# Moving the per-head sum of squares of the attention output from VectorE to ScalarE's accumulator output

A Trainium2 kernel in raw Bass, reviewed for correctness before it was run.

## The reference

~~~python
import numpy as np
import jax
import jax.numpy as jnp
def _softmax(x, axis=-1):
    return jax.nn.softmax(x, axis=axis)
def _gelu(x):
    return jax.nn.gelu(x, approximate=True)
def _silu(x):
    return jax.nn.silu(x)
def _sigmoid(x):
    return jax.nn.sigmoid(x)
def _layernorm(x, axis=-1, eps=1e-05):
    m = jnp.mean(x, axis=axis, keepdims=True)
    v = jnp.var(x, axis=axis, keepdims=True)
    return (x - m) / jnp.sqrt(v + eps)
def _scatter_add(tgt, idx, src, axis=0):
    return tgt.at[idx].add(src)
def _segment_sum(src, seg, n):
    return jax.ops.segment_sum(src, seg, n)
kernel_name = 'mk_prb_d1_jaxref_r8_897815'
def setup_inputs(seed: int=0):
    np.random.seed(seed)
    _w = jnp.asarray
    def _L0_attn_setup():
        import jax, jax.numpy as jnp
        import numpy as np
        H = 16
        DK = 128
        DV = 128
        M = 64
        EPS = 1e-05
        CLAMP = 32.0
        ROPE_BASE = 10000.0
        def _rope(x, cos, sin):
            x1, x2 = jnp.split(x, 2, axis=-1)
            return jnp.concatenate([x1 * cos - x2 * sin, x2 * cos + x1 * sin], axis=-1)
        key = jax.random.key(seed)
        ks = jax.random.split(key, 9)
        B, T, D = (1, 256, 256)
        sc = 0.02
        return {'hidden_states': jax.random.normal(ks[0], (B, T, D), jnp.float32), 'Wq': jax.random.normal(ks[1], (H * DK, D), jnp.float32) * sc, 'Wk': jax.random.normal(ks[2], (H * DK, D), jnp.float32) * sc, 'Wv': jax.random.normal(ks[3], (H * DV, D), jnp.float32) * sc, 'Wg': jax.random.normal(ks[4], (H * DV, D), jnp.float32) * sc, 'Wo': jax.random.normal(ks[5], (D, H * DV), jnp.float32) * sc, 'Ws1': jax.random.normal(ks[6], (16, D), jnp.float32) * sc, 'Ws2': jax.random.normal(ks[7], (H * M, 16), jnp.float32) * sc, 'bs2': jnp.zeros((H * M,), jnp.float32), 'g_norm_weight': jnp.ones((DV,), jnp.float32)}
    _L0_attn_in = _L0_attn_setup()
    def _L0_ffn_setup():
        import jax, jax.numpy as jnp
        import numpy as np
        BLOCK_SIZE = 32
        HIDDEN_SIZE = 256
        MLP_DIM = 2048
        NVFP4_LUT = jnp.array([0.0, 0.5, 1.0, 1.5, 2.0, 3.0, 4.0, 6.0, 0.0, -0.5, -1.0, -1.5, -2.0, -3.0, -4.0, -6.0], dtype=jnp.float32)
        def dequant_nvfp4(W_packed, scales, block=BLOCK_SIZE):
            N = W_packed.shape[0]
            low = W_packed & 15
            high = W_packed >> 4 & 15
            idx = jnp.stack([low, high], axis=-1).reshape(N, -1)
            vals = NVFP4_LUT[idx]
            K = vals.shape[1]
            vals = vals.reshape(N, K // block, block) * scales[:, :, None]
            return vals.reshape(N, K)
        key = jax.random.key(seed)
        ks = jax.random.split(key, 7)
        x = jax.random.normal(ks[0], (4, 32, HIDDEN_SIZE), dtype=jnp.float32)
        gate_W_packed = jax.random.randint(ks[1], (MLP_DIM, HIDDEN_SIZE // 2), 0, 32, dtype=jnp.int32)
        gate_scales = jax.random.uniform(ks[2], (MLP_DIM, HIDDEN_SIZE // BLOCK_SIZE), dtype=jnp.float32) * 0.1 + 0.001
        up_W_packed = jax.random.randint(ks[3], (MLP_DIM, HIDDEN_SIZE // 2), 0, 32, dtype=jnp.int32)
        up_scales = jax.random.uniform(ks[4], (MLP_DIM, HIDDEN_SIZE // BLOCK_SIZE), dtype=jnp.float32) * 0.1 + 0.001
        down_W_packed = jax.random.randint(ks[5], (HIDDEN_SIZE, MLP_DIM // 2), 0, 32, dtype=jnp.int32)
        down_scales = jax.random.uniform(ks[6], (HIDDEN_SIZE, MLP_DIM // BLOCK_SIZE), dtype=jnp.float32) * 0.1 + 0.001
        return {'x': x, 'gate_W_packed': gate_W_packed, 'gate_scales': gate_scales, 'up_W_packed': up_W_packed, 'up_scales': up_scales, 'down_W_packed': down_W_packed, 'down_scales': down_scales}
    _L0_ffn_in = _L0_ffn_setup()
    _d = {'L0_attn_hidden_states': _L0_attn_in['hidden_states'], 'L0_attn_Wq': _L0_attn_in['Wq'], 'L0_attn_Wk': _L0_attn_in['Wk'], 'L0_attn_Wv': _L0_attn_in['Wv'], 'L0_attn_Wg': _L0_attn_in['Wg'], 'L0_attn_Wo': _L0_attn_in['Wo'], 'L0_attn_Ws1': _L0_attn_in['Ws1'], 'L0_attn_Ws2': _L0_attn_in['Ws2'], 'L0_attn_bs2': _L0_attn_in['bs2'], 'L0_attn_g_norm_weight': _L0_attn_in['g_norm_weight'], 'L0_ffn_gate_W_packed': _L0_ffn_in['gate_W_packed'], 'L0_ffn_gate_scales': _L0_ffn_in['gate_scales'], 'L0_ffn_up_W_packed': _L0_ffn_in['up_W_packed'], 'L0_ffn_up_scales': _L0_ffn_in['up_scales'], 'L0_ffn_down_W_packed': _L0_ffn_in['down_W_packed'], 'L0_ffn_down_scales': _L0_ffn_in['down_scales']}
    _x0 = _d['L0_attn_hidden_states']
    _d['L0_attn_hidden_states'] = jax.random.normal(jax.random.fold_in(jax.random.key(seed), 1), (8, 256, 256), dtype=_x0.dtype)
    del _x0
    return _d
def reference(L0_attn_hidden_states, L0_attn_Wq, L0_attn_Wk, L0_attn_Wv, L0_attn_Wg, L0_attn_Wo, L0_attn_Ws1, L0_attn_Ws2, L0_attn_bs2, L0_attn_g_norm_weight, L0_ffn_gate_W_packed, L0_ffn_gate_scales, L0_ffn_up_W_packed, L0_ffn_up_scales, L0_ffn_down_W_packed, L0_ffn_down_scales):
    def _L0_attn_ref(hidden_states, Wq, Wk, Wv, Wg, Wo, Ws1, Ws2, bs2, g_norm_weight):
        import jax, jax.numpy as jnp
        import numpy as np
        H = 16
        DK = 128
        DV = 128
        M = 64
        EPS = 1e-05
        CLAMP = 32.0
        ROPE_BASE = 10000.0
        def _rope(x, cos, sin):
            x1, x2 = jnp.split(x, 2, axis=-1)
            return jnp.concatenate([x1 * cos - x2 * sin, x2 * cos + x1 * sin], axis=-1)
        B, T, D = hidden_states.shape
        hs = hidden_states
        q = (hs @ Wq.T).reshape(B, T, H, DK)
        k = (hs @ Wk.T).reshape(B, T, H, DK)
        pos = jnp.arange(T, dtype=jnp.float32)
        inv_freq = 1.0 / ROPE_BASE ** (jnp.arange(0, DK, 2, dtype=jnp.float32) / DK)
        ang = pos[:, None] * inv_freq[None, :]
        cos = jnp.cos(ang)[None, :, None, :]
        sin = jnp.sin(ang)[None, :, None, :]
        q = _rope(q, cos, sin).transpose(0, 2, 1, 3)
        k = _rope(k, cos, sin).transpose(0, 2, 1, 3)
        v = (hs @ Wv.T).reshape(B, T, H, DV).transpose(0, 2, 1, 3)
        s = hs @ Ws1.T @ Ws2.T + bs2
        s = jnp.clip(s, -CLAMP, CLAMP).reshape(B, T, H, M).transpose(0, 2, 1, 3)
        z = jax.lax.cumlogsumexp(s, axis=2)
        es = jnp.exp(s)
        enz = jnp.exp(-z)
        scale = DK ** (-0.5)
        mask = jnp.tril(jnp.ones((T, T), dtype=bool))
        A = jnp.einsum('bhtd,bhjd->bhtj', q, k) * scale
        A = jnp.where(mask, A, 0.0)
        ok = enz * jnp.einsum('bhtj,bhjm->bhtm', A, es)
        qv = jax.nn.softmax(ok, axis=-1)
        W2 = jnp.einsum('bhtm,bhjm->bhtj', qv * enz, es)
        W2 = jnp.where(mask, W2, 0.0)
        o = jnp.einsum('bhtj,bhjd->bhtd', W2, v)
        o = o.transpose(0, 2, 1, 3)
        g = (hs @ Wg.T).reshape(B, T, H, DV)
        o_n = o * jax.lax.rsqrt(jnp.mean(o * o, axis=-1, keepdims=True) + EPS) * g_norm_weight
        o_g = o_n * (g * jax.nn.sigmoid(g))
        return o_g.reshape(B, T, H * DV) @ Wo.T
    def _L0_ffn_ref(x, gate_W_packed, gate_scales, up_W_packed, up_scales, down_W_packed, down_scales):
        import jax, jax.numpy as jnp
        import numpy as np
        BLOCK_SIZE = 32
        HIDDEN_SIZE = 256
        MLP_DIM = 2048
        NVFP4_LUT = jnp.array([0.0, 0.5, 1.0, 1.5, 2.0, 3.0, 4.0, 6.0, 0.0, -0.5, -1.0, -1.5, -2.0, -3.0, -4.0, -6.0], dtype=jnp.float32)
        def dequant_nvfp4(W_packed, scales, block=BLOCK_SIZE):
            N = W_packed.shape[0]
            low = W_packed & 15
            high = W_packed >> 4 & 15
            idx = jnp.stack([low, high], axis=-1).reshape(N, -1)
            vals = NVFP4_LUT[idx]
            K = vals.shape[1]
            vals = vals.reshape(N, K // block, block) * scales[:, :, None]
            return vals.reshape(N, K)
        B, S, H = x.shape
        xt = x.reshape(B * S, H)
        Wg = dequant_nvfp4(gate_W_packed, gate_scales)
        Wu = dequant_nvfp4(up_W_packed, up_scales)
        Wd = dequant_nvfp4(down_W_packed, down_scales)
        gate = jnp.einsum('th,nh->tn', xt, Wg)
        up = jnp.einsum('th,nh->tn', xt, Wu)
        gelu = jnp.tanh(0.7978845608028654 * (gate + 0.044715 * gate ** 3)) * gate * 0.5 + gate * 0.5
        inter = gelu * up
        out = jnp.einsum('tn,hn->th', inter, Wd)
        return out.reshape(B, S, H)
    x = L0_attn_hidden_states
    xn = _layernorm(x, axis=-1)
    x = x + _L0_attn_ref(xn, L0_attn_Wq, L0_attn_Wk, L0_attn_Wv, L0_attn_Wg, L0_attn_Wo, L0_attn_Ws1, L0_attn_Ws2, L0_attn_bs2, L0_attn_g_norm_weight) + _L0_ffn_ref(xn, L0_ffn_gate_W_packed, L0_ffn_gate_scales, L0_ffn_up_W_packed, L0_ffn_up_scales, L0_ffn_down_W_packed, L0_ffn_down_scales)
    return x
_drawn_inputs = setup_inputs
def setup_inputs(seed=0):
    import zlib
    import numpy as np
    out = dict(_drawn_inputs(seed))
    spreads = {'L0_attn_bs2': (0.0, 0.8), 'L0_attn_g_norm_weight': (1.0, 0.6)}
    factors = {'L0_attn_Wq': 8.0,
     'L0_attn_Wk': 8.0,
     'L0_attn_Wv': 5.463,
     'L0_attn_Wg': 5.522,
     'L0_attn_Wo': 5.464,
     'L0_attn_Ws1': 8.0,
     'L0_attn_Ws2': 8.0}
    for name, (base, spread) in spreads.items():
        noise = np.random.default_rng([zlib.crc32(name.encode()), seed]).standard_normal(out[name].shape)
        drawn = base * np.exp(spread * noise) if base else spread * noise
        out[name] = jnp.asarray(drawn.astype(out[name].dtype))
    for name, factor in factors.items():
        out[name] = (out[name] * factor).astype(out[name].dtype)
    return out
~~~

## The kernel before

This version passed the check below.

Parts that the change does not touch are left out, as marked.

~~~python
from contextlib import ExitStack
import numpy as np
import concourse.bass as bass
from concourse import mybir
F32 = mybir.dt.float32
F32R = mybir.dt.float32r
F16 = mybir.dt.float16
I32 = mybir.dt.int32
ALU = mybir.AluOpType
ACT = mybir.ActivationFunctionType
AX_X = mybir.AxisListType.X
P = 128
B, T, D = 8, 256, 256
H, DK, DV, M = 16, 128, 128, 64
RANK = 16
MLP = 2048
HP = H // 2
BP = B // 2
TOK = 2 * T
KT = D // P
NT = TOK // P
NF = MLP // HP
EPS = 1e-5
CLAMP = 32.0
SCALE = DK ** -0.5
GELU_A, GELU_C = 0.044715, 0.7978845608028654
STEPS = HP * BP
GROUP = 32
SLOT_K = 3 * GROUP
WARM = 24
W_VG, W_QK, W_GU, W_OD = range(4)
def build(nc, x, w_qkvg, w_packed, w_scaled, w_slot, w_slot1, g_norm, rope_tab, out):
    with ExitStack() as ctx:
        def sb(name, shape, dt=F32):
            return ctx.enter_context(nc.sbuf_tensor(name, shape, dt))
        def sem(name):
            return ctx.enter_context(nc.semaphore(name))
# ... lines 38 to 66 left out
        G = [sb(f"G{i}", [P, NT * 256]) for i in range(2)]
        th = [sb(f"th{i}", [P, 256]) for i in range(2)]
        At = [sb(f"At{i}", [P, 3, P]) for i in range(4)]
        Wt = [sb(f"Wt{i}", [P, 2, P]) for i in range(4)]
        state = sb("state", [P, 2, DV])
        sm = sb("sm", [P, TOK])
        qe = sb("qe", [P, TOK])
        osq = sb("osq", [P, TOK])
        og = sb("og", [P, NT * 256])
        ogT = [[sb(f"ogT_{s}{h}", [P, TOK], F32R) for h in range(2)] for s in ("hi", "lo")]
# ... lines 77 to 82 left out
        rs2 = sb("rs2", [P, 8])
        ms = sb("ms", [P, 8])
        msn = sb("msn", [P, 8])
        mse = sb("mse", [P, 8])
# ... lines 87 to 91 left out
        bank = [ctx.enter_context(nc.psum_tensor(f"bank{i}", [P, 512], F32)) for i in range(8)]
# ... lines 93 to 105 left out
        scales_set, out_w, gn_half = sem("scales_set"), sem("out_w"), sem("gn_half")
        A_off, state_off, v_ready, gtanh, p_ready, osq_done = (
            sem("A_off"), sem("state_off"), sem("v_ready"), sem("gtanh"), sem("p_ready"), sem("osq_done"))
        ogT_hi, ff_sq, ff_tanh, inter_hi = sem("ogT_hi"), sem("ff_sq"), sem("ff_tanh"), sem("inter_hi")
        swapped, es_ready, J_ready, w_hi = sem("swapped"), sem("es_ready"), sem("J_ready"), sem("w_hi")
        xh_done, h1_done, ws1_hi = sem("xh_done"), sem("h1_done"), sem("ws1_hi")
        A_diag, W_diag, G_ready, okz_done, mx_done = (
            sem("A_diag"), sem("W_diag"), sem("G_ready"), sem("okz_done"), sem("mx_done"))
        rs_done, rs2_done, ms_done, msn_done, mse_done, scal_done = (
            sem("rs_done"), sem("rs2_done"), sem("ms_done"), sem("msn_done"),
            sem("mse_done"), sem("scal_done"))
        og_done, ogT_lo, acc_done, qe_ready = sem("og_done"), sem("ogT_lo"), sem("acc_done"), sem("qe_ready")
# ... lines 118 to 135 left out
        xn = [og[:, :].rearrange("p (n d) -> p n d", n=NT), G[1][:, :].rearrange("p (n d) -> p n d", n=NT),
              xb[:, :, :], xb[:, :, :]]
        ws1 = osq[:, 0:KT * P].rearrange("p (k n) -> p k n", k=KT)
        xhl = (xh, xl)
        def wait(eng, s, value):
            if not isinstance(value, int) or value > 0:
                eng.wait_ge(s, value)
        def tokens(bp, tile=None):
            return slice(bp * TOK, (bp + 1) * TOK) if tile is None else slice(
                bp * TOK + tile * P, bp * TOK + (tile + 1) * P)
        def weight_bank(st, i):
            return pj[i] if st == STEPS - 1 and i > 1 else sc[i % 2]
        def last_bank(h, part):
            return (sc, rg)[part][h]
# ... lines 150 to 159 left out
        def _(sp):
# ... lines 161 to 187 left out
            for b in range(2):
                rows = slice((BP - 1) * NT + 2 * b, (BP - 1) * NT + 2 * b + 2)
                sp.wait_ge(acc_done, 2 * STEPS - 1 + b)
                sp.dma_start(out_rows[:, rows, :], acc[:, rows, :]).then_inc(out_sent, 16)
            sp.wait_ge(out_sent, 16 * (BP + 1))
        @block.tensor
        def _(pe):
# ... lines 195 to 239 left out
            def slot_reads(st):
                pe.wait_ge(A_off, 4 * st + 4)
                pe.wait_ge(J_ready, st + 1)
                for b in range(2):
                    c = b * T
                    halves = [(rg[0][h * M:(h + 1) * M, :], At[2 * h + b], slice(h * M, (h + 1) * M)) for h in range(2)]
                    for dst, a, m in halves:
                        pe.matmul(dst[:, c:c + T], esJ[:, 2 * b, m], a[:, 0:2, :].rearrange("p n t -> p (n t)"),
# ... lines 248 to 258 left out
            def slot_weights(st, bp, b):
                t0 = b * T
                pair = [(weight_bank(st, 2 * b + h), slice(h * M, (h + 1) * M)) for h in range(2)]
                for tt in range(2):
                    t = slice(t0 + tt * P, t0 + (tt + 1) * P)
                    for dst, g in pair:
                        mm = pe.matmul(dst[:, tt * P:(tt + 1) * P], esT[bp % 2][g, t], qe[g, t], start=True, stop=True)
                mm.then_inc(W_full, 2)
            def slot_states(st, bp):
                pe.wait_ge(v_ready, 4 * st + 4)
                for b in range(2):
                    for h in range(2):
                        m = slice(h * M, (h + 1) * M)
                        mm = pe.matmul(sc[1][m, b * DV:(b + 1) * DV], esJ[:, 2 * b, m],
                                       vS[bp % 2][:, 2 * b, h * DV:(h + 1) * DV], start=True, stop=True)
                mm.then_inc(state_full, 1)
            def carried(st, last):
# ... lines 276 to 278 left out
                for b in range(2):
                    t = slice(b * T + P, (b + 1) * T)
                    for h in range(2):
                        g = slice(h * M, (h + 1) * M)
                        pe.matmul(rg[h][:, (2 * b + 1) * DV:(2 * b + 2) * DV], qe[g, t], state[g, b, :],
                                  start=b == 0, stop=False)
            def values(st, bp, h):
                pe.wait_ge(W_diag, 4 * st + 3 + h)
                for i in range(NT):
                    mm = pe.matmul(rg[h][:, i * DV:(i + 1) * DV], Wt[i // 2 * 2 + h][:, i % 2, :],
                                   vS[bp % 2][:, i, h * DV:(h + 1) * DV], start=False, stop=i == NT - 1)
                mm.then_inc(o_full, 1)
            def gated_transpose(done):
                for h in range(2):
                    pe.wait_ge(og_done, 2 * done - 1 + h)
                    for i in range(NT):
                        mm = pe.transpose(rg[h][:, i * P:(i + 1) * P],
                                          og[:, i * 256 + h * DV:i * 256 + (h + 1) * DV], ident[:, :])
                    mm.then_inc(ogT_full, 1)
            def outputs(done, b, hp, free_okz):
# ... lines 299 to 305 left out
                for tt in range(2):
                    cols = slice((2 * b + tt) * P, (2 * b + tt + 1) * P)
                    for s in range(4):
                        src = ogT if s < 2 else inter
# ... lines 310 to 313 left out
            def last_transpose(h):
                pe.wait_ge(og_done, 2 * STEPS - 1 + h)
                for i in range(NT):
                    mm = pe.transpose(last_bank(h, i // 2)[:, i % 2 * P:(i % 2 + 1) * P],
                                      og[:, i * 256 + h * DV:i * 256 + (h + 1) * DV], ident[:, :])
                    if i % 2 == 1:
                        mm.then_inc(ogT_full, 1)
            def last_outputs(i, units):
                cols = slice(i * P, (i + 1) * P)
                for s in units:
                    src = ogT if s < 2 else inter
# ... lines 325 to 365 left out
            def stage(hp, bp, first, last):
# ... lines 367 to 452 left out
                if last:
                    pe.wait_ge(inter_done, 2 * STEPS)
                else:
                    pe.wait_ge(W_diag, 4 * st + 2)
                slot_weights(st, bp, 1)
                carried(st, last)
                if last:
                    pe.wait_ge(inter_lo, 2 * STEPS)
                    last_outputs(0, (2, 3))
                    last_outputs(1, (2, 3))
# ... lines 463 to 474 left out
        def _(act):
# ... lines 476 to 496 left out
                act.activation(scaled[:, 0:512], scaled[:, 0:512], ACT.Copy, scale=2.0 ** 14)
                act.activation(scaled[:, 512:768], scaled[:, 512:768], ACT.Copy, scale=2.0 ** 13).then_inc(scales_set, 1)
            def prepare_out(hp):
                act.wait_ge(w_lo, 4 * hp + W_QK + 1)
                act.activation(od_raw[:, 0:512], scaled[:, 768:1280], ACT.Copy, scale=gn[:, 0:1]).then_inc(out_w, 1)
            def split_slot(hp):
                wait(act, S_full, BP * hp)
                act.wait_ge(ws2_in, 16 * hp + 16)
                act.activation(ws2[:, :], ws2_raw[:, :], ACT.Copy).then_inc(ws2_hi, 1)
            def copy_v(n, par, i):
                act.wait_ge(vg_full, 4 * n + i + 1)
                if i == 0:
                    wait(act, o_full, 2 * (n - 1))
                act.activation(vS[par][:, i, :], pj[i][:, 0:256], ACT.Copy).then_inc(v_ready, 1)
                wait(act, G_ready, 4 * n + i - 1)
                act.activation(th[i % 2][:, :], pj[i][:, 256:512], ACT.Tanh, scale=0.5).then_inc(gtanh, 1)
            def swap_halves(n, i):
                act.wait_ge(qk_full, 4 * n + i + 1)
                wait(act, roped, 4 * n + i - 1)
                act.activation(xs[i % 2][0:64, :], pj[i][64:128, :], ACT.Copy)
                act.activation(xs[i % 2][64:128, :], pj[i][0:64, :], ACT.Copy).then_inc(swapped, 1)
            def slot_exp(n, par):
                act.wait_ge(clip_done, n + 1)
                act.activation(esT[par][:, :], esT[par][:, :], ACT.Exp).then_inc(es_ready, 1)
            def copy_J(n, src):
                act.wait_ge(E_full, n + 1)
                wait(act, ok_full, n)
                act.activation(esJ[:, :, :].rearrange("p n m -> p (n m)"), src, ACT.Copy).then_inc(J_ready, 1)
            def softmax_exp(st):
                act.wait_ge(mx_done, st + 1)
                wait(act, pT_full, st)
                wait(act, rs_done, st)
                src = sc[1]
                for g in range(8):
                    c = slice(g * M, (g + 1) * M)
                    ins = act.activation(sm[:, c], src[:, c], ACT.Exp, bias=mx[:, g:g + 1], accum_out=ssum[:, g:g + 1])
                ins.then_inc(p_ready, 1)
            def off_diagonal(st, i):
                act.wait_ge(A_diag, 4 * st + i + 1)
                act.activation(At[i][:, 1, :], sc[i % 2][:, P:2 * P], ACT.Copy, scale=SCALE).then_inc(A_off, 1)
            def copy_state(st):
                act.wait_ge(state_full, st + 1)
                act.activation(state[:, :, :].rearrange("p b d -> p (b d)"), sc[1][:, 0:2 * DV],
                               ACT.Copy).then_inc(state_off, 1)
            def square_o(st, h):
                act.wait_ge(o_full, 2 * st + h + 1)
                wait(act, ms_done, 2 * st + h)
                act.activation(osq[:, :], rg[h][:, :], ACT.Square).then_inc(osq_done, 1)
            def gated_hi(done, h):
                act.wait_ge(ogT_full, 2 * (done - 1) + h + 1)
                wait(act, out_full, 2 * (done - 1))
                act.activation(ogT[0][h][:, :], rg[h][:, :], ACT.Copy).then_inc(ogT_hi, 1)
            def gate_square(st, e):
                act.wait_ge(ffn_full, 4 * st + 2 * e + 1)
                wait(act, inter_done, 2 * (st - 1) + e + 1)
                act.activation(ffa[e][:, :], pj[2 * e][:, :], ACT.Square,
                               scale=GELU_A ** 0.5).then_inc(ff_sq, 1)
            def gate_tanh(st, e):
                act.wait_ge(ff_arg, 2 * st + e + 1)
                act.activation(ffb[e][:, :], ffb[e][:, :], ACT.Tanh, scale=GELU_C).then_inc(ff_tanh, 1)
            def hidden_hi(st, e):
                act.wait_ge(inter_done, 2 * st + e + 1)
                wait(act, out_full, 2 * st)
                act.activation(inter[0][e][:, :], ffb[e][:, :], ACT.Copy).then_inc(inter_hi, 1)
            def x_hi(bp, k, src):
                act.wait_ge(xT_full, KT * bp + k + 1)
                act.activation(xh[:, k, tokens(bp)], src[:, :], ACT.Copy).then_inc(xh_done, 1)
            def inner_copy(bp, src):
                act.wait_ge(h1_full, bp + 1)
                for g in range(2):
                    rows = slice(g * GROUP, g * GROUP + RANK)
                    act.activation(h1[rows, bp, :], src[rows, :], ACT.Copy).then_inc(h1_done, 1)
            act.wait_ge(raw0_in, 16)
            act.activation(wvg[0][:, 0, :], raw_k[:, 0, 512:1024], ACT.Copy).then_inc(vg0_hi, 1)
            act.activation(wvg[0][:, 1, :], raw_k[:, 1, 512:1024], ACT.Copy).then_inc(w_hi, 1)
            x_hi(0, 0, rg[0])
            x_hi(0, 1, rg[1])
            split_hi(0, W_QK)
            act.wait_ge(ws1_in, 16)
            for k in range(KT):
                ins = act.activation(ws1_s[0][:, k, :], ws1[:, k, :], ACT.Copy)
            ins.then_inc(ws1_hi, 1)
            prepare_scales(0)
            copy_v(0, 0, 0)
            copy_v(0, 0, 1)
            split_slot(0)
            copy_v(0, 0, 2)
            copy_v(0, 0, 3)
            split_hi(0, W_GU)
            swap_halves(0, 0)
            act.wait_ge(const_set, 4)
            inner_copy(0, rg[0])
            swap_halves(0, 1)
            x_hi(1, 0, rg[1])
# ... lines 591 to 640 left out
                    hidden_hi(st, 1)
                softmax_exp(st)
                if not last:
                    copy_v(st + 1, npar, 2)
                    copy_v(st + 1, npar, 3)
                    hidden_hi(st, 0)
                    hidden_hi(st, 1)
                if not last:
                    swap_halves(st + 1, 0)
                if prep:
                    inner_copy(prep, sc[0])
                if not last:
                    swap_halves(st + 1, 1)
                    copy_J(st + 1, rg[1][:, :])
                if bp == 3 and more:
                    split_hi(hp + 1, W_GU)
                if bp == 2 and more:
                    split_slot(hp + 1)
                if not last:
                    swap_halves(st + 1, 2)
                if not last:
                    swap_halves(st + 1, 3)
                square_o(st, 0)
                square_o(st, 1)
            each_stage(act, stage)
            for h in range(2):
                for p in range(2):
                    act.wait_ge(ogT_full, 2 * (STEPS - 1) + 2 * h + p + 1)
                    act.activation(ogT[0][h][:, p * 256:(p + 1) * 256], last_bank(h, p)[:, 0:256],
                                   ACT.Copy).then_inc(last_hi, 1)
        @block.vector
        def _(dve):
            cos = rope[:, 0, :].unsqueeze(1).to_broadcast([P, 2, T])
            sin = rope[:, 1, :].unsqueeze(1).to_broadcast([P, 2, T])
            def two(ap):
                return ap.rearrange("p (b t) -> p b t", b=2)
            def score_diagonal(st, i):
                dve.wait_ge(A_full, 4 * st + i + 1)
                wait(dve, ok_full, st)
                src = sc[i % 2][:, 0:3 * P].rearrange("p (n t) -> p n t", n=3)
                dve.tensor_tensor(At[i][:, 0:3:2, :], src[:, 0:3:2, :], mask_a[:, :, :], ALU.mult).then_inc(A_diag, 1)
            def weight_diagonal(st, i):
                dve.wait_ge(W_full, 4 * st + i + 1)
                wait(dve, o_full, 2 * st)
                src = weight_bank(st, i)[:, 0:2 * P].rearrange("p (n t) -> p n t", n=2)
                dve.tensor_tensor(Wt[i][:, :, :], src, mask_w[:, :, :], ALU.mult).then_inc(W_diag, 1)
            def sum_squares(st, h):
                dve.wait_ge(osq_done, 2 * st + h + 1)
                wait(dve, msn_done, st)
                dve.tensor_reduce(ms[:, h:8:2], osq[:, :].rearrange("p (g d) -> p g d", g=4),
                                  AX_X, ALU.add).then_inc(ms_done, 1)
            def norm_arg(done):
                dve.wait_ge(ms_done, 2 * done)
                dve.wait_ge(rs2_done, done)
                wait(dve, mse_done, done - 1)
                dve.tensor_tensor(msn[:, :], ms[:, :], rs2[:, :], ALU.mult).then_inc(msn_done, 1)
                dve.wait_ge(msn_done, done)
                wait(dve, pow_done, done - 1)
                dve.tensor_scalar(mse[:, :], msn[:, :], 1.0 / DV, EPS, ALU.mult, ALU.add).then_inc(mse_done, 1)
            def gate_scale(done):
                dve.wait_ge(pow_done, done)
                wait(dve, og_done, 2 * (done - 1))
                dve.tensor_tensor(scal[:, :], rstd[:, :], rs[:, :], ALU.mult).then_inc(scal_done, 1)
                dve.wait_ge(scal_done, done)
                wait(dve, ogT_full, 2 * (done - 1))
            def gate_o(par, h):
                for i in range(NT):
                    c = slice(i * 256 + h * DV, i * 256 + (h + 1) * DV)
                    ins = dve.scalar_tensor_tensor(
                        out=og[:, c], in0=rg[h][:, i * DV:(i + 1) * DV], scalar=scal[:, 2 * i + h:2 * i + h + 1],
                        in1=G[par][:, c], op0=ALU.mult, op1=ALU.mult)
                ins.then_inc(og_done, 1)
            def gated_lo(done, h):
                dve.wait_ge(ogT_hi, 2 * (done - 1) + h + 1)
                wait(dve, out_full, 2 * (done - 1))
                dve.tensor_tensor(ogT[1][h][:, :], rg[h][:, :], ogT[0][h][:, :].bitcast(F32),
                                  ALU.subtract).then_inc(ogT_lo, 1)
            def clip(n, par, src):
                dve.wait_ge(S_full, n + 1)
                wait(dve, W_full, 4 * (n - 1))
                wait(dve, scan_done, 2 * (n - 1))
                dve.tensor_scalar(esT[par][:, :], src, CLAMP, -CLAMP, ALU.min, ALU.max).then_inc(clip_done, 1)
            def gate_g(n, par, i):
                dve.wait_ge(gtanh, 4 * n + i + 1)
                if i == 0:
                    wait(dve, og_done, 2 * (n - 1))
                dve.scalar_tensor_tensor(out=G[par][:, i * 256:(i + 1) * 256], in0=th[i % 2][:, :], scalar=1.0,
                                         in1=pj[i][:, 256:512], op0=ALU.add, op1=ALU.mult).then_inc(G_ready, 1)
            def cumulate(n, par):
                dve.wait_ge(es_ready, n + 1)
                wait(dve, qe_ready, n - 1)
                for b in range(2):
                    c = slice(b * T, (b + 1) * T)
                    dve.tensor_tensor_scan(enzT[par][:, c], esT[par][:, c], esT[par][:, c], 0.0,
                                           ALU.add, ALU.max).then_inc(scan_done, 1)
            def invert(n, par, b):
                dve.wait_ge(scan_done, 2 * n + b + 1)
                c = slice(b * T, (b + 1) * T)
                dve.reciprocal(enzT[par][:, c], enzT[par][:, c]).then_inc(enz_ready, 1)
            def softmax_in(st, par):
# ... lines 741 to 744 left out
            def softmax_max(st):
                dve.wait_ge(K_full, st + 1)
                wait(dve, p_ready, st)
                dve.tensor_reduce(mx[:, :], sc[1][:, :].rearrange("p (g m) -> p g m", m=M),
                                  AX_X, ALU.max, negate=True).then_inc(mx_done, 1)
            def softmax_inverse(st):
                dve.wait_ge(p_ready, st + 1)
                wait(dve, scal_done, st)
                dve.reciprocal(rs[:, :], ssum[:, :]).then_inc(rs_done, 1)
                dve.wait_ge(rs_done, st + 1)
                wait(dve, msn_done, st)
                dve.tensor_tensor(rs2[:, :], rs[:, :], rs[:, :], ALU.mult).then_inc(rs2_done, 1)
            def add_share(done, bp, b):
                dve.wait_ge(out_full, 2 * (done - 1) + b + 1)
                wait(dve, acc_done, 2 * (done - 1) + b)
                a = acc[:, bp * NT + 2 * b:bp * NT + 2 * b + 2, :].rearrange("p n c -> p (n c)")
                dve.tensor_tensor(a, rg[1 - b][:, :], a, ALU.add).then_inc(acc_done, 1)
            def gate_arg(st, e):
                dve.wait_ge(ff_sq, 2 * st + e + 1)
                wait(dve, inter_lo, 2 * (st - 1) + e + 1)
                dve.scalar_tensor_tensor(out=ffb[e][:, :], in0=ffa[e][:, :], scalar=1.0, in1=pj[2 * e][:, :],
                                         op0=ALU.add, op1=ALU.mult).then_inc(ff_arg, 1)
            def gate_gelu(st, e):
                dve.wait_ge(ff_tanh, 2 * st + e + 1)
                dve.scalar_tensor_tensor(out=ffa[e][:, :], in0=ffb[e][:, :], scalar=1.0, in1=pj[2 * e][:, :],
                                         op0=ALU.add, op1=ALU.mult).then_inc(ff_gelu, 1)
            def hidden(st, e):
                dve.wait_ge(ff_gelu, 2 * st + e + 1)
# ... lines 773 to 784 left out
            def decode(hp, part):
                if part == 0:
                    dve.wait_ge(packed_in, 16 * hp + 16)
                    ins = dve.tensor_scalar(packed[:, :], packed[:, :], 0xFF, None, ALU.bitwise_and)
                else:
                    dve.wait_ge(code_step, 5 * hp + part)
                if part == 1:
                    ins = dve.scalar_tensor_tensor(out=codes[:, :], in0=packed[:, :], scalar=12, in1=packed[:, :],
                                                   op0=ALU.logical_shift_left, op1=ALU.bitwise_or)
                if part == 2:
                    ins = dve.tensor_scalar(packed[:, :], codes[:, :], 9, 0x0E000E00, ALU.logical_shift_left,
                                            ALU.bitwise_and)
                if part == 3:
                    ins = dve.tensor_scalar(codes[:, :], codes[:, :], 12, -0x7FFF8000, ALU.logical_shift_left,
                                            ALU.bitwise_and)
                if part == 4:
                    ins = dve.tensor_tensor(packed[:, :], packed[:, :], codes[:, :], ALU.bitwise_or)
                ins.then_inc(code_step, 1)
            def x_stats(bp):
                dve.wait_ge(x_in[bp], 16)
# ... lines 805 to 813 left out
                dve.wait_ge(mv_done, (bp + 1) * NT)
                dve.tensor_scalar(mse[:, 0:NT], mv[:, :, 1], EPS, None, ALU.add).then_inc(var_done, 1)
            def x_scale(bp):
                dve.wait_ge(xpow_done, bp + 1)
                if bp == 3:
                    dve.wait_ge(xT_full, KT * bp)
                for i in range(NT):
                    ins = dve.tensor_scalar(xn[bp][:, i, :], acc[:, bp * NT + i, :], mv[:, i, 0:1],
                                            rstd[:, i:i + 1], ALU.subtract, ALU.mult)
                ins.then_inc(xn_done, 1)
            def x_lo(bp, k, src):
                dve.wait_ge(xh_done, KT * bp + k + 1)
                dve.tensor_tensor(xl[:, k, tokens(bp)], src[:, :], xh[:, k, tokens(bp)].bitcast(F32),
                                  ALU.subtract).then_inc(xl_done, 1)
            def slot_lo(hp):
                rows = slice(GROUP, 2 * GROUP)
                dve.wait_ge(ws2_hi, hp + 1)
                dve.tensor_tensor(ws2[rows, :], ws2_raw[rows, :], ws2[rows, :].bitcast(F32),
                                   ALU.subtract).then_inc(ws2_lo, 4)
            def inner_lo(bp, src):
                dve.wait_ge(h1_done, 2 * bp + 2)
                dve.tensor_tensor(h1[2 * GROUP:2 * GROUP + RANK, bp, :], src[0:RANK, :],
                                  h1[0:RANK, bp, :].bitcast(F32), ALU.subtract).then_inc(h1_lo, 1)
            x_stats(0)
            x_scale(0)
            x_lo(0, 0, rg[0])
            x_lo(0, 1, rg[1])
            for part in range(5):
                decode(0, part)
            slot_lo(0)
            for i in range(NT):
                gate_g(0, 0, i)
            x_stats(1)
            dve.wait_ge(const_in, 32)
            dve.wait_ge(consts, 1)
            rope_cos(0, 0)
            rope_sin(0, 0)
            x_scale(1)
            rope_cos(0, 1)
            rope_sin(0, 1)
            inner_lo(0, rg[0])
            x_lo(1, 0, rg[1])
            rope_cos(0, 2)
            rope_sin(0, 2)
            x_lo(1, 1, rg[1])
            rope_cos(0, 3)
            rope_sin(0, 3)
            def stage(hp, bp, first, last):
                st = 4 * hp + bp
                par, npar, pbp = bp % 2, (bp + 1) % 2, (bp - 1) % BP
                more = hp < HP - 1
                if bp == 3 and more:
                    slot_lo(hp + 1)
                prep = st + 2 if st < 2 else None
                score_diagonal(st, 0)
                if not first:
                    sum_squares(st - 1, 1)
                score_diagonal(st, 1)
                if first:
                    clip(0, 0, rg[0][:, :])
                else:
                    norm_arg(st)
                gate_arg(st, 0)
                if first:
                    gate_gelu(st, 0)
                    inner_lo(1, rg[1])
                else:
                    gate_scale(st)
                    gate_o(npar, 0)
                score_diagonal(st, 2)
                if not first:
                    gate_o(npar, 1)
                    gate_gelu(st, 0)
                score_diagonal(st, 3)
                hidden(st, 0)
                if first:
                    cumulate(0, 0)
                gate_arg(st, 1)
                if prep:
                    x_stats(prep)
                if not first:
                    gated_lo(st, 0)
                if not last:
                    clip(st + 1, npar, sc[0][:, :])
                if not first:
                    gated_lo(st, 1)
                gate_gelu(st, 1)
                hidden(st, 1)
                if prep:
                    x_scale(prep)
                if not last:
                    gate_g(st + 1, npar, 0)
                    if first:
                        invert(0, 0, 0)
                    else:
                        cumulate(st + 1, npar)
                    gate_g(st + 1, npar, 1)
                if first:
                    invert(0, 0, 1)
                    cumulate(1, 1)
                softmax_in(st, par)
                if prep:
                    x_lo(prep, 0, sc[0])
                if not last and not prep:
                    invert(st + 1, npar, 0)
                softmax_max(st)
                if prep:
                    x_lo(prep, 1, sc[0])
                    invert(st + 1, npar, 0)
                if not first:
                    add_share(st, pbp, 0)
                if bp == 2 and more:
                    decode(hp + 1, 2)
                if bp == 3 and more:
                    decode(hp + 1, 4)
                if not last:
                    invert(st + 1, npar, 1)
                    gate_g(st + 1, npar, 2)
                softmax_inverse(st)
                if not first:
                    add_share(st, pbp, 1)
                if not last:
                    gate_g(st + 1, npar, 3)
                slot_query(st, par)
                if bp == 1 and more:
                    decode(hp + 1, 0)
                if not last:
                    rope_cos(st + 1, 0)
                    rope_sin(st + 1, 0)
                if prep:
                    inner_lo(prep, sc[0])
                weight_diagonal(st, 0)
                weight_diagonal(st, 1)
                if not last:
                    rope_cos(st + 1, 1)
                    rope_sin(st + 1, 1)
                weight_diagonal(st, 2)
                weight_diagonal(st, 3)
                if not last:
                    rope_cos(st + 1, 2)
                    rope_sin(st + 1, 2)
                    rope_cos(st + 1, 3)
                    rope_sin(st + 1, 3)
                sum_squares(st, 0)
                if bp == 1 and more:
                    decode(hp + 1, 1)
                if bp == 2 and more:
                    decode(hp + 1, 3)
            def last_gate(h):
                c = slice(h, 8, 2)
                dve.wait_ge(ms_done, 2 * STEPS - 1 + h)
                if h == 0:
                    dve.wait_ge(rs2_done, STEPS)
                    dve.wait_ge(pow_done, STEPS - 1)
                dve.tensor_tensor(msn[:, c], ms[:, c], rs2[:, c], ALU.mult).then_inc(msn_done, 1)
                dve.wait_ge(msn_done, STEPS + h)
                dve.tensor_scalar(mse[:, c], msn[:, c], 1.0 / DV, EPS, ALU.mult, ALU.add).then_inc(mse_done, 1)
                if h == 0:
                    sum_squares(STEPS - 1, 1)
                dve.wait_ge(pow_done, STEPS + h)
                if h == 0:
                    dve.wait_ge(og_done, 2 * (STEPS - 1))
                    dve.wait_ge(ogT_full, 2 * (STEPS - 1))
                dve.tensor_tensor(scal[:, c], rstd[:, c], rs[:, c], ALU.mult).then_inc(scal_done, 1)
                dve.wait_ge(scal_done, STEPS + h)
                gate_o((BP - 1) % 2, h)
            def last_gated_lo(h):
                for p in range(2):
                    c = slice(p * 256, (p + 1) * 256)
                    dve.wait_ge(last_hi, 2 * h + p + 1)
                    dve.tensor_tensor(ogT[1][h][:, c], last_bank(h, p)[:, 0:256], ogT[0][h][:, c].bitcast(F32),
                                      ALU.subtract).then_inc(last_lo, 1)
            def last_share(i):
                dve.wait_ge(out_full, 2 * (STEPS - 1) + i + 1)
                a = acc[:, (BP - 1) * NT + i, :]
                ins = dve.tensor_tensor(a, pj[i][:, 0:D], a, ALU.add)
                if i % 2 == 1:
                    ins.then_inc(acc_done, 1)
            each_stage(dve, stage)
            last_gate(0)
            last_gate(1)
            last_gated_lo(0)
            last_gated_lo(1)
            for i in range(NT):
                last_share(i)
        @block.gpsimd
        def _(pool):
            def split_lo(hp, which):
                pool.wait_ge(w_hi, 4 * hp + which + 1)
                if which == W_VG:
                    dst, src, hi = wvg[1][:, :, :], raw_k[:, :, 512:1024], wvg[0][:, :, :]
                elif which == W_QK:
                    dst, src, hi = wqk[1][:, :, :], raw_k[:, :, 0:512], wqk[0][:, :, :]
                elif which == W_GU:
                    dst, src, hi = wgu[1][:, :, :], mlp_raw, wgu[0][:, :, :]
                else:
                    dst, src, hi = (wod[1][:, :, :].rearrange("p s c -> p (s c)"), od_raw,
                                    wod[0][:, :, :].rearrange("p s c -> p (s c)"))
                pool.tensor_tensor(dst, src, hi.bitcast(F32), ALU.subtract).then_inc(w_lo, 1)
            def dequantise(hp, which):
                halves = packed[:, :].bitcast(F16).rearrange("p (n two) -> p n two", two=2)
                pool.wait_ge(code_step, 5 * hp + 5)
                pool.wait_ge(scales_set, hp + 1)
                if which == W_GU:
                    pool.wait_ge(w_lo, 4 * hp + W_QK + 1)
# ... lines 1019 to 1025 left out
            def rotate(n, i):
                pool.wait_ge(cos_done, 4 * n + i + 1)
                pool.wait_ge(sin_done, 4 * n + i + 1)
                wait(pool, A_full, 4 * n)
                pool.tensor_tensor(qkT[:, i, :], ra[i % 2][:, :], xs[i % 2][:, :], ALU.add).then_inc(roped, 1)
            def norm_pow(done):
                pool.wait_ge(mse_done, done)
# ... lines 1033 to 1049 left out
            for m in (mask_a, mask_w):
                ins = pool.affine_select(out=m[:, :, :], in_=m[:, :, :], compare_op=ALU.is_ge, fill=0.0, base=0,
                                         pattern=[[0, 2], [1, P]], channel_multiplier=-1)
            ins.then_inc(consts, 1)
            def x_pow(bp):
                pool.wait_ge(var_done, bp + 1)
# ... lines 1056 to 1097 left out
            for h in range(2):
                c = slice(h, 8, 2)
                pool.wait_ge(mse_done, STEPS + h)
                if h == 0:
                    pool.wait_ge(scal_done, STEPS - 1)
                pool.tensor_tensor(rstd[:, c], mse[:, c], mhalf[:, c], ALU.pow).then_inc(pow_done, 1)
def lay_out(a):
# ... lines 1105 to 1134 left out
def kernel(**inputs):
# ... lines 1136 to 1140 left out
    args = [nc.dram_tensor(f"in_{n}", a.shape, mybir.dt.from_np(a.dtype), kind="ExternalInput").ap()
            for n, a in arrays.items()]
    out = nc.dram_tensor("out_0", (B, T, D), F32, kind="ExternalOutput").ap()
# ... lines 1144 to 1147 left out
~~~

## The change

The RMS norm of the attention output needs one sum of squares per token tile and head. ScalarE used to square `rg[h]` into `osq`, and VectorE then reduced `osq` into `ms`. Now ScalarE squares one 128-column block at a time and its `accum_out` writes the block's sum straight into `ms`. This removes two VectorE reductions and a cross-engine hand-off from every stage.

~~~diff
--- before.py
+++ after.py
@@ -539,10 +539,13 @@
                 act.activation(state[:, :, :].rearrange("p b d -> p (b d)"), sc[1][:, 0:2 * DV],
                                ACT.Copy).then_inc(state_off, 1)
             def square_o(st, h):
                 act.wait_ge(o_full, 2 * st + h + 1)
-                wait(act, ms_done, 2 * st + h)
-                act.activation(osq[:, :], rg[h][:, :], ACT.Square).then_inc(osq_done, 1)
+                wait(act, msn_done, st)
+                for i in range(NT):
+                    c = slice(i * DV, (i + 1) * DV)
+                    ins = act.activation(osq[:, c], rg[h][:, c], ACT.Square, accum_out=ms[:, 2 * i + h:2 * i + h + 1])
+                ins.then_inc(ms_done, 1)
             def gated_hi(done, h):
                 act.wait_ge(ogT_full, 2 * (done - 1) + h + 1)
                 wait(act, out_full, 2 * (done - 1))
                 act.activation(ogT[0][h][:, :], rg[h][:, :], ACT.Copy).then_inc(ogT_hi, 1)
@@ -683,13 +686,8 @@
                 dve.wait_ge(W_full, 4 * st + i + 1)
                 wait(dve, o_full, 2 * st)
                 src = weight_bank(st, i)[:, 0:2 * P].rearrange("p (n t) -> p n t", n=2)
                 dve.tensor_tensor(Wt[i][:, :, :], src, mask_w[:, :, :], ALU.mult).then_inc(W_diag, 1)
-            def sum_squares(st, h):
-                dve.wait_ge(osq_done, 2 * st + h + 1)
-                wait(dve, msn_done, st)
-                dve.tensor_reduce(ms[:, h:8:2], osq[:, :].rearrange("p (g d) -> p g d", g=4),
-                                  AX_X, ALU.add).then_inc(ms_done, 1)
             def norm_arg(done):
                 dve.wait_ge(ms_done, 2 * done)
                 dve.wait_ge(rs2_done, done)
                 wait(dve, mse_done, done - 1)
@@ -865,10 +863,8 @@
                 if bp == 3 and more:
                     slot_lo(hp + 1)
                 prep = st + 2 if st < 2 else None
                 score_diagonal(st, 0)
-                if not first:
-                    sum_squares(st - 1, 1)
                 score_diagonal(st, 1)
                 if first:
                     clip(0, 0, rg[0][:, :])
                 else:
@@ -953,9 +949,8 @@
                     rope_cos(st + 1, 2)
                     rope_sin(st + 1, 2)
                     rope_cos(st + 1, 3)
                     rope_sin(st + 1, 3)
-                sum_squares(st, 0)
                 if bp == 1 and more:
                     decode(hp + 1, 1)
                 if bp == 2 and more:
                     decode(hp + 1, 3)
@@ -967,10 +962,8 @@
                     dve.wait_ge(pow_done, STEPS - 1)
                 dve.tensor_tensor(msn[:, c], ms[:, c], rs2[:, c], ALU.mult).then_inc(msn_done, 1)
                 dve.wait_ge(msn_done, STEPS + h)
                 dve.tensor_scalar(mse[:, c], msn[:, c], 1.0 / DV, EPS, ALU.mult, ALU.add).then_inc(mse_done, 1)
-                if h == 0:
-                    sum_squares(STEPS - 1, 1)
                 dve.wait_ge(pow_done, STEPS + h)
                 if h == 0:
                     dve.wait_ge(og_done, 2 * (STEPS - 1))
                     dve.wait_ge(ogT_full, 2 * (STEPS - 1))
~~~

## The check

The check is the build for the chip, then a run in the instruction-level simulator with its race detector on. The run must end, and the outputs must be finite and agree with the reference within bounds. The ways it can end:

A. it passes
B. a data race: two accesses to the same memory (SBUF, PSUM or DRAM) that nothing orders, a PSUM bank conflict among them
C. a semaphore race: a wait that different increments can meet, or an increment or clear that is not ordered with a wait and can change what the wait sees
D. deadlock or hang: instructions wait on each other for ever, whether the build finds the cycle, the simulator stops, or the run times out
E. NaN or inf turns up in an output or on the way
F. wrong values: finite, but they differ from the reference by more than the check allows
G. a read of memory that was never written or still holds another tile's data, or an access out of bounds
H. the build refuses the kernel: no space, an operand or instruction that the hardware rules do not allow, or a check of the builder such as low-precision accumulation
I. the chip stops the program with an error

## The review, before the run

**Layout of `ms`: safe.** The old reduction wrote group g of half h to `ms[:, h:8:2]`, which is column 2g+h. The new code writes `ms[:, 2 * i + h:2 * i + h + 1]` from `rg[h][:, i*DV:(i+1)*DV]`, the same column. All eight columns are written in each stage before `norm_arg` reads them. `softmax_exp` already uses `accum_out` on [P,1] columns of `ssum` from a PSUM source, with only the last instruction incrementing.

**Counts: safe.** `ms_done` still rises by 2 per stage, now from ScalarE.
- `norm_arg(done)` waits for 2·done, which is both halves of stage done−1.
- `last_gate(h)` waits for 2·STEPS−1+h, which is exactly `square_o(STEPS-1, h)`.
- `osq_done` is no longer incremented, and its only visible waiter was deleted.

**`ms` reuse: safe.** `wait(act, msn_done, st)` covers `norm_arg(st)`, the last reader of the previous values. That reader sits early in stage st and its own waits are for `ms_done` ≥ 2·st, `rs2_done` ≥ st and VectorE's earlier `mse_done` ≥ st−1, so no cycle forms. At st = 0 the wait is skipped and there is no earlier reader.

**PSUM `rg[h]`: safe.** `gate_o` reads the bank only after `ms_done`, through `norm_arg` or `last_gate`. PE's transposes follow `og_done`. In the tail, VectorE's `gate_o` on `rg[0]` may overlap ScalarE's square of `rg[1]`, but those are different banks.

**Lost transitive orders.** VectorE no longer meets ScalarE before `score_diagonal(st+1, 0)` and `(st+1, 1)`. Those have their own `A_full` and `ok_full` waits. ScalarE no longer meets VectorE's stage tail at `square_o(st, 1)`. The visible ScalarE helpers carry their own waits (`inter_done`, `G_ready`, `roped`, `rs_done`, `out_full`).

**`osq` as `ws1` staging.** The first square overwrites that alias under the same `o_full` wait as before, so nothing changes there.

**`osq` between the two halves: the doubtful place.** `square_o(st, 0)` writes `osq[:, 0:512]` in four pieces. `square_o(st, 1)` then writes the same 512 columns.
- Before, `wait(act, ms_done, 2 * st + h)` stood between them. At h = 1 it required 2·st+1, which came only after the first half had been written and read.
- Now the second call waits for `o_full` ≥ 2·st+2 and `msn_done` ≥ st. `o_full` comes from `values(st, bp, 1)`, which depends on `W_diag` and not on the first square. `msn_done` ≥ st was met early in the stage.
- No semaphore therefore says that the first half's writes have landed. The conflict exists at st = 0 already. From one stage to the next the order does hold, through `ms_done`, VectorE and `msn_done`.

Nothing reads `osq` any more, so the values cannot suffer, and ScalarE's queue is strict FIFO. What is left is whether the detector accepts program order on one engine for write after write. Elsewhere the kernel waits even on its own engine's semaphores, for example `wait(dve, mse_done, done - 1)` before rewriting `msn`. Every other ScalarE or VectorE buffer in view has a completion chain between two writes. `osq` is the only one without.

**Interleaved `ms` in the tail: second doubt.** `last_gate(0)` reads `ms[:, 0:8:2]` while ScalarE may be writing columns 1, 3, 5 and 7. The bytes are disjoint, so this is safe if the detector follows strides exactly.

**Numerics.** These are fp32 sums of the same 128 squares; any difference in rounding is negligible.

The least trusted place is the write-after-write on `osq` between h = 0 and h = 1.

A 0.42, B 0.48, C 0.02, D 0.03, E 0.01, F 0.02, G 0.01, H 0.01, I 0.00

Forecast: B

## The result

The version failed with a data race.

~~~text
RaceCondition: Single-core race (core 0)
WRITE(osq) without proper synchronization with prior op WRITE(osq) which is Activation instruction #79, but this WRITE is only synchronized with Activation instructions through #74.
Prior Instruction I-7654 : ACT Activation wait:S[o_full]>=1 out=[dt.float32@osq_set:[[512, 128], [1, 128]], dt.float32@ms_set:[[8, 128], [1, 1]]] in=[dt.float32@bank6_set:[[512, 128], [1, 128]], 0, 1, 0] func=ActivationFunctionType.Square 
Current Instruction I-7659 : ACT Activation wait:S[o_full]>=2 out=[dt.float32@osq_set:[[512, 128], [1, 128]], dt.float32@ms_set+1:[[8, 128], [1, 1]]] in=[dt.float32@bank7_set:[[512, 128], [1, 128]], 0, 1, 0] func=ActivationFunctionType.Square 
~~~

## The repair

A later version passed the same check. Against the failing version:

~~~diff
--- before.py
+++ after.py
@@ -66,18 +66,19 @@
         vS = [sb(f"vS{i}", [P, NT, 256]) for i in range(2)]
         G = [sb(f"G{i}", [P, NT * 256]) for i in range(2)]
         th = [sb(f"th{i}", [P, 256]) for i in range(2)]
         At = [sb(f"At{i}", [P, 3, P]) for i in range(4)]
         Wt = [sb(f"Wt{i}", [P, 2, P]) for i in range(4)]
         state = sb("state", [P, 2, DV])
         sm = sb("sm", [P, TOK])
         qe = sb("qe", [P, TOK])
         osq = sb("osq", [P, TOK])
+        osq1 = sb("osq1", [P, TOK])
         og = sb("og", [P, NT * 256])
         ogT = [[sb(f"ogT_{s}{h}", [P, TOK], F32R) for h in range(2)] for s in ("hi", "lo")]
         inter = [[sb(f"inter_{s}{e}", [P, TOK], F32R) for e in range(2)] for s in ("hi", "lo")]
         ffa = [sb(f"ffa{i}", [P, TOK]) for i in range(2)]
         ffb = [sb(f"ffb{i}", [P, TOK]) for i in range(2)]
         mx = sb("mx", [P, 8])
         ssum = sb("ssum", [P, 8])
         rs = sb("rs", [P, 8])
         rs2 = sb("rs2", [P, 8])
@@ -98,20 +99,20 @@
         ws1_in, const_in, out_sent = sem("ws1_in"), sem("const_in"), sem("out_sent")
         A_full, S_full, W_full, E_full = sem("A_full"), sem("S_full"), sem("W_full"), sem("E_full")
         state_full = sem("state_full")
         ok_full, K_full, pT_full, o_full, ogT_full, out_full = (
             sem("ok_full"), sem("K_full"), sem("pT_full"), sem("o_full"), sem("ogT_full"), sem("out_full"))
         vg_full, qk_full, ffn_full = sem("vg_full"), sem("qk_full"), sem("ffn_full")
         xT_full, h1_full = sem("xT_full"), sem("h1_full")
         ws2_hi = sem("ws2_hi")
         scales_set, out_w, gn_half = sem("scales_set"), sem("out_w"), sem("gn_half")
-        A_off, state_off, v_ready, gtanh, p_ready, osq_done = (
-            sem("A_off"), sem("state_off"), sem("v_ready"), sem("gtanh"), sem("p_ready"), sem("osq_done"))
+        A_off, state_off, v_ready, gtanh, p_ready = (
+            sem("A_off"), sem("state_off"), sem("v_ready"), sem("gtanh"), sem("p_ready"))
         ogT_hi, ff_sq, ff_tanh, inter_hi = sem("ogT_hi"), sem("ff_sq"), sem("ff_tanh"), sem("inter_hi")
         swapped, es_ready, J_ready, w_hi = sem("swapped"), sem("es_ready"), sem("J_ready"), sem("w_hi")
         xh_done, h1_done, ws1_hi = sem("xh_done"), sem("h1_done"), sem("ws1_hi")
         A_diag, W_diag, G_ready, okz_done, mx_done = (
             sem("A_diag"), sem("W_diag"), sem("G_ready"), sem("okz_done"), sem("mx_done"))
         rs_done, rs2_done, ms_done, msn_done, mse_done, scal_done = (
             sem("rs_done"), sem("rs2_done"), sem("ms_done"), sem("msn_done"),
             sem("mse_done"), sem("scal_done"))
         og_done, ogT_lo, acc_done, qe_ready = sem("og_done"), sem("ogT_lo"), sem("acc_done"), sem("qe_ready")
@@ -537,19 +538,19 @@
             def copy_state(st):
                 act.wait_ge(state_full, st + 1)
                 act.activation(state[:, :, :].rearrange("p b d -> p (b d)"), sc[1][:, 0:2 * DV],
                                ACT.Copy).then_inc(state_off, 1)
             def square_o(st, h):
                 act.wait_ge(o_full, 2 * st + h + 1)
                 wait(act, msn_done, st)
                 for i in range(NT):
                     c = slice(i * DV, (i + 1) * DV)
-                    ins = act.activation(osq[:, c], rg[h][:, c], ACT.Square, accum_out=ms[:, 2 * i + h:2 * i + h + 1])
+                    ins = act.activation((osq, osq1)[h][:, c], rg[h][:, c], ACT.Square, accum_out=ms[:, 2 * i + h:2 * i + h + 1])
                 ins.then_inc(ms_done, 1)
             def gated_hi(done, h):
                 act.wait_ge(ogT_full, 2 * (done - 1) + h + 1)
                 wait(act, out_full, 2 * (done - 1))
                 act.activation(ogT[0][h][:, :], rg[h][:, :], ACT.Copy).then_inc(ogT_hi, 1)
             def gate_square(st, e):
                 act.wait_ge(ffn_full, 4 * st + 2 * e + 1)
                 wait(act, inter_done, 2 * (st - 1) + e + 1)
                 act.activation(ffa[e][:, :], pj[2 * e][:, :], ACT.Square,
~~~

## Which parts matter

Each of these was run through the same check:

- only the part of the repair at lines 75 to 75 (from `og = sb("og", [P, NT * 256])`) of the failing version: failed with a data race, as before
- only the part of the repair at lines 107 to 108 (from `A_off, state_off, v_ready, gtanh, p_ready, osq_done = (`) of the failing version: failed with a data race, as before
- the repair without its part at lines 107 to 108 (from `A_off, state_off, v_ready, gtanh, p_ready, osq_done = (`) of the failing version: passed the check
- the repair without its part at lines 546 to 546 (from `ins = act.activation(osq[:, c], rg[h][:, c], ACT.Square, accum_out=ms[`) of the failing version: failed with a data race, as before

## Why

**The fault.** Both halves of `square_o` write one scratch buffer:

`ins = act.activation(osq[:, c], rg[h][:, c], ACT.Square, accum_out=ms[:, 2 * i + h:2 * i + h + 1])`

For h = 0 and h = 1 the slice `c` runs over the same four 128-column blocks of `osq`. No wait in `square_o` holds the second half's writes until the first half's have completed.

**Before the change.** `wait(act, ms_done, 2 * st + h)` stood there. At h = 1 it needed `ms_done` ≥ 2·st+1. VectorE raised that count only after `sum_squares(st, 0)` had waited for `osq_done` and read `osq`. The wait guarded the reader, and it also ordered ScalarE's two writes through VectorE. The change removed the reader and this wait with it.

**After the change.** The second half waits for two things.

- `o_full` ≥ 2·st+2 comes from PE's `values(st, bp, 1)`. In the code shown, that waits on `W_diag`, which has no dependence on the first square.
- `wait(act, msn_done, st)` covers only the previous stage, and for st = 0 the helper `wait` emits nothing.

**The tool's numbers.** The prior instruction waits for `S[o_full]>=1`, so 2·st+h+1 = 1, giving st = 0 and h = 0. It writes column 0 of `ms`, so i = 0. The current one waits for `S[o_full]>=2` and writes `ms_set+1`, so st = 0, h = 1, i = 0. Both write the first 128 columns of `osq`. By the tool's report, the second write is ordered only behind ScalarE's activations up to #74, and the first write is #79. The detector does not take program order on ScalarE as proof that #79 has finished, so it reports write against write.

By the same waits every stage has this gap; st = 0 is merely the first. From one stage to the next, order holds. `norm_arg(st)` waits for `ms_done` ≥ 2·st, which is both halves of stage st−1. It then raises `msn_done` to st, and ScalarE waits for that.

**The repair.** Two lines work together: `osq1 = sb("osq1", [P, TOK])`, and the activation's output `(osq, osq1)[h][:, c]`. Each half then has its own buffer, and the next write to the same buffer comes one stage later, behind `msn_done`. This is a cure: the shared bytes are gone, with no wait added.

The runs agree. Adding `osq1` alone still races, and the repair without the activation line still races. The activation line without the allocation was not run, and it would name a buffer that does not exist.

Deleting the unused `osq_done` semaphore has nothing to do with the fault. That part alone fails as before, and the repair without it passes.

**Not settled.** Counting back from #79 over the code shown, past the four activations of `swap_halves(1, 2)` and `swap_halves(1, 3)`, #74 is the one in `copy_J(1, rg[1][:, :])`; which of PE's waits orders ScalarE behind it cannot be fixed with certainty, since parts of PE's waits are left out. Putting `wait(act, ms_done, 2 * st + h)` back beside the `msn_done` wait should also order the two writes, now on ScalarE's own increment; not run.

## On a chip

Probably only the checker objects: in the code shown nothing reads the squares in `osq` any more, and the sums in `ms` go to separate columns, so whichever write lands last changes no result. This rests on the code, and on the Trainium skill's PSUM page, which states that ScalarE's queue is strict FIFO; no chip run is shown.

## The review in hindsight

The review was right in both cause and letter. The deciding step was to put real values into the second call's waits: "Now the second call waits for `o_full` ≥ 2·st+2 and `msn_done` ≥ st", followed by the observation that `o_full` depends on `W_diag` and not on the first square. It also placed the conflict "at st = 0 already" and showed that the order from stage to stage holds. The tool report confirms the first point, and the passing repair is consistent with the second.

The question it left open was whether program order on ScalarE would satisfy the detector. It leaned towards no by pointing at the kernel's own habit of waiting on its own engine's semaphores, such as `wait(dve, mse_done, done - 1)`. That inference was sound, though 0.48 against 0.42 for a pass shows it was held loosely.

Its second doubt, strided `ms` columns read in the tail while their neighbours are written, proved harmless in this check: the repaired version keeps that pattern and passes.

## What to carry to other kernels

When a change deletes the reader of a buffer, check whether the reader's semaphore was also what ordered two writes to that buffer. A scratch output that nobody reads is still a write. In this check, these two ScalarE writes to the same bytes needed a completion chain or separate buffers; program order on the engine was not enough. Giving each half its own scratch buffer removed the conflict here without adding a wait; check that the next write to each buffer is still ordered behind the last one, as `msn_done` does here.
